# A change to a kernel

A Trainium2 kernel in raw Bass. Each change is traced through the code before it is run; then its result is given, and at the end why.

## The inputs

The reference program's inputs, by name, type and shape:

~~~text
x: float32 [8, 64, 224, 224]
L0_conv_W_id: float32 [64, 64, 3, 3]
L0_conv_b_id: float32 [64]
L0_conv_W_dl: float32 [64, 64]
L0_conv_b_dl: float32 [64]
L0_conv_W_al: float32 [64, 64]
L0_conv_b_al: float32 [64]
L0_conv_W1_low: float32 [4, 64]
L0_conv_W2_low: float32 [64, 4]
L0_conv_W_dh: float32 [192, 192]
L0_conv_b_dh: float32 [192]
L0_conv_W_ah: float32 [192, 192]
L0_conv_b_ah: float32 [192]
L0_conv_W1_high: float32 [12, 192]
L0_conv_W2_high: float32 [192, 12]
L0_conv_W_enc: float32 [64, 256, 3, 3]
L0_conv_b_enc: float32 [64]
~~~

## The kernel

This version passes the check below. Parts that the changes do not touch are left out, as marked.

~~~python
from contextlib import ExitStack
import numpy as np
import concourse.bass as bass
from concourse import mybir
ALU = mybir.AluOpType
ACT = mybir.ActivationFunctionType
AX = mybir.AxisListType
F32 = mybir.dt.float32
F16 = mybir.dt.float16
B, C, H, W = 8, 64, 224, 224
HW = H * W
G = 32
P = 128
HALF = H // 2
EPS = 1e-5
TAPS = 9
WP = W + 2
R = 8
NB = HALF // R
# ... lines 20 to 31 stand in the diff
SROWS = H + 2 + ER
CG = 8
DEC_LO = [-0.07576571478927333, -0.02963552764599851, 0.49761866763201545, 0.8037387518059161,
          0.29785779560527736, -0.09921954357684722, -0.012603967262037833, 0.0322231006040427]
DEC_HI = [-0.0322231006040427, -0.012603967262037833, 0.09921954357684722, 0.29785779560527736,
          -0.8037387518059161, 0.49761866763201545, 0.02963552764599851, -0.07576571478927333]
MX = [0, 0, 6, 0, 0, 1, 1, 4, 5, 1, 3, 0, 0, 0, 3, 2]
MY = [0, 1, 0, 5, 2, 0, 2, 0, 0, 6, 0, 4, 6, 3, 5, 2]
NK = len(MX)
# ... lines 41 to 43 left out
NG = 2 * NF
NS1 = 2 * H + NG
SUBBAND = [1, 2, 3]
def constants():
    def circulant(taps, dil):
        m = np.zeros((H, H))
        for k, f in enumerate(taps):
# ... lines 51 to 66 left out
    partner = np.zeros((P, 3, P))
    for p in range(P):
        for k, q in enumerate((p ^ 1, p ^ C, p ^ 1 ^ C)):
            partner[q, k, p] = 1.0
# ... lines 71 to 78 left out
    inside = np.zeros((TAPS, H + ER, W), np.float16)
    for t in range(TAPS):
        dy, dx = t // 3 - 1, t % 3 - 1
        inside[t, max(0, -dy):H - max(0, dy), max(0, -dx):W - max(0, dx)] = 1.0
    f = np.float32
    return {
        "fh": fh.reshape(2, HALF, NS1).transpose(1, 0, 2).astype(f),
        "fw": np.stack([fw_hi, fw_lo], 1).reshape(2, HALF, 2, 2 * W).transpose(1, 0, 2, 3),
        "gw": moved.reshape(2, HALF, NG).transpose(1, 0, 2).astype(f),
        "of_mean": of_mean.astype(f),
        "partner": partner.astype(f),
# ... lines 90 to 92 left out
        "inside": inside.reshape(TAPS, (H + ER) * W),
    }
def conv_preact(nc, t, out):
    x = t["x"]
    scratch = nc.dram_tensor("row_filtered", (2, HALF, SROWS, 2 * P), F16, kind="Internal").ap()
    with ExitStack() as top:
        def sb(stack, name, shape, dt=F32):
            return stack.enter_context(nc.sbuf_tensor(name, shape, dt))
        def sem(stack, name):
# ... lines 102 to 108 stand in the diff
        gmean = sb(top, "gmean", [P, 1])
        dev = sb(top, "dev", [P, 4])
        dev2 = sb(top, "dev2", [P, 4])
        gvar = sb(top, "gvar", [P, 1])
        mhalf = sb(top, "mhalf", [P, 1])
        root = sb(top, "root", [P, 1])
        newt = sb(top, "newt", [P, 2])
        norm = sb(top, "norm", [P, 2])
        w_hi = sb(top, "w_hi", [P, TAPS, C], F16)
        w_lo = [sb(top, f"w_lo{s}", [P, 6, C], F16) for s in range(2)]
        w_max = sb(top, "w_max", [P, 1])
        b_id = sb(top, "b_id", [P, 1])
        def combine(dve, chain, base, ps):
            def step(n, ins):
                ins.then_inc(chain, 1)
                dve.wait_ge(chain, base + n)
            step(1, dve.tensor_copy(quad[:, 1:4, :], ps))
            step(2, dve.tensor_copy(quad[:, 0, :], mv[:, :]))
            step(3, dve.tensor_reduce(gsum[:, 0:1], quad[:, :, 0], AX.X, ALU.add))
            step(4, dve.tensor_scalar(gmean[:, :], gsum[:, 0:1], 0.25, None, ALU.mult))
            step(5, dve.tensor_scalar(dev[:, :], quad[:, :, 0], gmean[:, 0:1], None, ALU.subtract))
            step(6, dve.tensor_tensor(dev2[:, :], dev[:, :], dev[:, :], ALU.mult))
            step(7, dve.tensor_tensor(dev[:, :], dev2[:, :], quad[:, :, 1], ALU.add))
            step(8, dve.tensor_reduce(gsum[:, 1:2], dev[:, :], AX.X, ALU.add))
        def commit(dve, chain, base):
            def step(n, ins):
                ins.then_inc(chain, 1)
                dve.wait_ge(chain, base + n)
            step(1, dve.tensor_tensor(newt[:, 0:1], root[:, :], root[:, :], ALU.mult))
            step(2, dve.tensor_tensor(newt[:, 1:2], newt[:, 0:1], gvar[:, :], ALU.mult))
            step(3, dve.tensor_scalar(newt[:, 0:1], newt[:, 1:2], -0.5, 1.5, ALU.mult, ALU.add))
            step(4, dve.tensor_tensor(norm[:, 0:1], root[:, :], newt[:, 0:1], ALU.mult))
            step(5, dve.scalar_tensor_tensor(norm[:, 1:2], gmean[:, :], -1.0, norm[:, 0:1],
                                             ALU.mult, ALU.mult))
        with ExitStack() as s1:
            CR = 14
            NCH = HALF // CR
            xc = [sb(s1, f"xc{i}", [P, CR * W]) for i in range(2)]
            w32 = sb(s1, "w32", [P, TAPS, C])
            wn = sb(s1, "wn", [P, TAPS, C])
            wl = sb(s1, "wl", [P, TAPS, C], F16)
# ... lines 150 to 154 left out
            aggregated = sem(s1, "aggregated")
            partners_done = sem(s1, "partners_done")
            chain1 = sem(s1, "chain1")
            mhalf_set = sem(s1, "mhalf_set")
            var_ready = sem(s1, "var_ready")
            root_ready = sem(s1, "root_ready")
# ... lines 161 to 163 left out
            with nc.Block() as block:
                @block.sync
                def _(sp):
                    sp.dma_start(partner[:, :, :], t["partner"]).then_inc(consts_in, 16)
                    for s in range(2):
                        sp.dma_start(w32[C * s:C * s + C, :, :], t["w_id"]).then_inc(consts_in, 16)
                        sp.dma_start(b_id[C * s:C * s + C, :], t["b_id"]).then_inc(consts_in, 16)
                    with sp.Fori(0, NCH // 2) as i:
                        for n in range(2):
                            sp.wait_ge(chunk_used, 2 * i + n + 1)
                            for s in range(2):
                                src = x[0, :, bass.ds(s * HALF + (2 * i + n) * CR, CR), :]
                                sp.dma_start(xc[n][C * s:C * s + C, :],
                                             src.rearrange("c h w -> c (h w)")).then_inc(chunk_in[n], 16)
                @block.vector
                def _(dve):
                    def step(n, ins):
                        ins.then_inc(wchain, 1)
                        dve.wait_ge(wchain, n)
                    dve.memset(mhalf[:, :], -0.5).then_inc(mhalf_set, 1)
                    dve.memset(winv[:, :], 0.0).then_inc(chunk_used, 2)
                    dve.wait_ge(chunk_used, 2)
                    for s in range(2):
                        dve.memset(w_lo[s][:, :, :], 0.0).then_inc(mhalf_set, 1)
# ... lines 188 to 192 left out
                    step(1, dve.tensor_scalar(w_max[:, :], wmx[:, 1:2], 1e-30, None, ALU.max))
                    step(2, dve.reciprocal(winv[:, :], w_max[:, :]))
                    step(3, dve.tensor_scalar(wn[:, :, :], w32[:, :, :], winv[:, 0:1], None, ALU.mult))
                    step(4, dve.tensor_copy(w_hi[:, :, :], wn[:, :, :]))
                    step(5, dve.tensor_tensor(wl[:, :, :], wn[:, :, :], w_hi[:, :, :], ALU.subtract))
# ... lines 198 to 205 left out
                    with dve.Fori(0, NCH // 2) as i:
                        for n in range(2):
                            dve.wait_ge(chunk_in[n], 32 * i + 32)
                            for k in range(per):
                                ins = dve.bn_stats(
                                    records[:, bass.ds((2 * i + n) * per + k, 1), :].rearrange("p a b -> p (a b)"),
                                    xc[n][:, k * NT:k * NT + NT])
                            ins.then_inc(chunk_used, 1)
                    dve.wait_ge(chunk_used, NCH + 2)
                    dve.bn_aggr(mv[:, :], records[:, :, :].rearrange("p a b -> p (a b)")).then_inc(aggregated, 1)
                    dve.wait_ge(partners_done, 1)
                    combine(dve, chain1, 0, psum[7][:, 0:6].rearrange("p (a b) -> p a b", a=3))
                    dve.tensor_scalar(gvar[:, :], gsum[:, 1:2], 0.25, EPS, ALU.mult, ALU.add).then_inc(var_ready, 1)
                    dve.wait_ge(root_ready, 1)
                    commit(dve, chain1, 8)
                @block.tensor
                def _(pe):
                    pe.wait_ge(consts_in, 80)
                    pe.wait_ge(aggregated, 1)
                    for k in range(3):
                        mm = pe.matmul(psum[7][:, 2 * k:2 * k + 2], partner[:, k, :], mv[:, :], start=True, stop=True)
                    mm.then_inc(partners_done, 1)
                @block.gpsimd
                def _(pool):
                    pool.wait_ge(wmax_part, 1)
                    pool.partition_all_reduce(wmx[:, 1:2], wmx[:, 0:1], P, bass.bass_isa.ReduceOp.max).then_inc(wmax_all, 1)
                    pool.wait_ge(mhalf_set, 1)
                    pool.wait_ge(var_ready, 1)
                    pool.tensor_tensor(root[:, :], gvar[:, :], mhalf[:, :], ALU.pow).then_inc(root_ready, 1)
# ... lines 235 to 237 left out
        with ExitStack() as pre:
# ... lines 239 to 241 left out
            with ExitStack() as s2:
                xg = [sb(s2, f"xg{i}", [HALF, 2, CG, HALF]) for i in range(2)]
                rows = sb(s2, "rows", [HALF, H, 2, 2, C], F16)
# ... lines 245 to 262 left out
                with nc.Block() as block:
                    @block.sync
                    def _(sp):
                        sp.dma_start(fh[:, :, :], t["fh"]).then_inc(fh_in, 16)
                        sp.dma_start(ident[:, :], t["ident"]).then_inc(fh_in, 16)
                        sp.wait_ge(zrow_ready, 1)
                        for wc in range(2):
                            sp.dma_start(scratch[wc, :, 0, :], zrow[:, 0:2 * P]).then_inc(zeros_out, 16)
                            sp.dma_start(scratch[wc, :, H + 1:SROWS, :].rearrange("w r e -> w (r e)"),
                                         zrow[:, :]).then_inc(zeros_out, 16)
                        for k in range(2 * NGR):
                            wc, g = k // NGR, k % NGR
                            if k >= 2:
                                sp.wait_ge(product, CG * (k - 1))
                            for hc in range(2):
                                src = x[0, g * CG:g * CG + CG, hc * HALF:hc * HALF + HALF, wc * HALF:wc * HALF + HALF]
                                sp.dma_start(xg[k % 2][:, hc, :, :], src.rearrange("c h w -> h c w"))\
                                  .then_inc(group_in[k % 2], 16)
                        sp.wait_ge(zeros_out, 64)
                    @block.tensor
                    def _(pe):
# ... lines 284 to 288 left out
                        for wc in range(2):
                            with pe.Fori(0, NGR // 2) as i:
                                for n in range(2):
                                    g = wc * NGR + 2 * i + n
                                    pe.wait_ge(group_in[n], 32 * (wc * (NGR // 2) + i) + 32)
                                    for c in range(CG):
                                        pe.wait_ge(scaled, CG * g + c + 1)
                                        for hc in range(2):
                                            mm = pe.matmul(psum[c][0:HALF, 0:NS1], xg[n][:, hc, c, :], fh[:, hc, :],
                                                           start=(hc == 0), stop=(hc == 1))
                                        mm.then_inc(product, 1)
                    @block.scalar
                    def _(act):
                        act.wait_ge(row_ready, 3)
                        for wc in range(2):
                            with act.Fori(0, NGR // 2) as i:
                                for n in range(2):
                                    g = wc * NGR + 2 * i + n
                                    for c in range(CG):
# ... lines 308 to 310 left out
                                        for p in range(2):
                                            act.activation(tmp[:, c % 4, p * H:p * H + H], psum[c][0:HALF, p * H:p * H + H],
                                                           ACT.Identity, scale=norm_row[0:HALF, 0, ch],
                                                           bias=norm_row[0:HALF, 1 + p, ch])
                                        act.activation(
                                            u_sum[:, wc, ch, :].rearrange("p a b -> p (a b)"), psum[c][0:HALF, 2 * H:NS1],
                                            ACT.Identity).then_inc(scaled, 1)
# ... lines 318 to 349 left out
                    def _(pool):
                        for wc in range(2):
                            pool.wait_ge(split, C * (wc + 1) + 4)
                            pool.dma_start(scratch[wc, :, 1:H + 1, :].rearrange("w r e -> w (r e)"),
                                           rows[:, :, :, :, :].rearrange("w r k p c -> w (r k p c)")).then_inc(rows_out, 16)
                        pool.wait_ge(rows_out, 32)
            with ExitStack() as s3:
# ... lines 357 to 395 left out
                HN = TAPS * C // 2
                with nc.Block() as block:
                    @block.sync
                    def _(sp):
                        for n in names:
                            sp.dma_start(c3[n][(slice(None),) * len(t[n].shape)], t[n]).then_inc(in3, 16)
                        sp.wait_ge(brow_ready, 2)
                        sp.dma_start(b32[0:TAPS, :], brow[0:1, :].rearrange("a (t e) -> a t e", t=TAPS)).then_inc(b32_in, 16)
                    @block.tensor
                    def _(pe):
                        pe.wait_ge(in3, 16 * len(names))
                        for u in range(NG):
                            for wc in range(2):
                                mm = pe.matmul(psum[0][0:C, u * NG:u * NG + NG], u_sum[:, wc, :, u], c3["gw"][:, wc, :],
                                               start=(wc == 0), stop=(wc == 1))
                        mm.then_inc(t_done, 1)
                        pe.wait_ge(s_ready, 1)
                        pe.matmul(psum[1][0:C, 0:NK], c3["wd_low"][:, :], sk[:, 0, :], start=True, stop=True)
                        for g in range(2):
                            for j in range(3):
                                mm = pe.matmul(psum[1][0:96, NK * (1 + g):NK * (2 + g)],
                                               c3["wd_high"][:, j, 96 * g:96 * g + 96], sk[:, SUBBAND[j], :],
                                               start=(j == 0), stop=(j == 2))
                        mm.then_inc(y_done, 1)
                        pe.wait_ge(y_ready, 1)
                        pe.matmul(psum[2][0:4, 0:1], c3["w1_low"][:, :], y[0:C, 0:1], start=True, stop=True)
                        for g in range(2):
                            mm = pe.matmul(psum[2][0:12, 1:2], c3["w1_high"][:, g, :], y[:, 1 + g:2 + g],
                                           start=(g == 0), stop=(g == 1))
                        mm.then_inc(z_done, 1)
                        pe.wait_ge(z_ready, 2)
                        pe.matmul(psum[3][0:C, 0:1], c3["w2_low"][:, :], z[0:4, 0:1], start=True, stop=True)
                        for g in range(2):
                            mm = pe.matmul(psum[3][0:96, 1 + g:2 + g], c3["w2_high"][:, 96 * g:96 * g + 96], z[0:12, 1:2],
                                           start=True, stop=True)
                        mm.then_inc(sc_done, 1)
                        pe.wait_ge(was_ready, 6)
                        for sw in range(2):
                            for n in range(2):
                                ps = psum[4 + 2 * sw + n]
                                cols = slice(n * HN, n * HN + HN)
                                for sh in range(2):
# ... lines 438 to 442 left out
                                    for g in range(2):
                                        pe.matmul(o, was_high[:, g, C * (sub - 1):C * sub], c3["enc_high"][:, g, cols],
                                                  start=(g == 0), stop=(g == 1))
                        for n in range(2):
                            cols = slice(n * HN, n * HN + HN)
                            o = psum[n][0:1, 0:HN]
                            pe.matmul(o, bs[0:C, 0:1], c3["enc_low"][:, cols], start=True, stop=False)
                            for g in range(2):
                                mm = pe.matmul(o, bs[:, 1 + g:2 + g], c3["enc_high"][:, g, cols], start=False, stop=(g == 1))
                        mm.then_inc(e_done, 1)
# ... lines 453 to 458 left out
                    def _(dve):
                        count = [0]
                        def step(ins):
                            count[0] += 1
                            ins.then_inc(dch, 1)
# ... lines 464 to 471 left out
                        step(dve.tensor_scalar(tn[:, :], tc[:, :], norm[0:C, 0:1], None, ALU.mult))
                        tv = tn[:, :].rearrange("c (a u b v) -> c a u b v", a=2, u=NF, b=2)
                        so = sk[:, :, :].rearrange("c (a b) k -> c a b k", a=2)
                        for k in range(NK):
                            ins = dve.tensor_copy(so[:, :, :, k], tv[:, :, MX[k], :, MY[k]])
                        count[0] += 1
                        ins.then_inc(dch, 1)
# ... lines 479 to 500 left out
                        for sw in range(2):
                            for n in range(2):
                                ins = dve.tensor_copy(e32[:, sw, n * HN:n * HN + HN], psum[4 + 2 * sw + n][:, 0:HN])
                        step(ins)
# ... lines 505 to 521 left out
                        wv = [w[:, :, :, :].rearrange("p s t e -> p (s t) e") for w in weff]
                        step(dve.tensor_copy(wv[0], ev))
                        step(dve.tensor_copy(bw[0][:, :], bn[:, :]))
                        step(dve.tensor_tensor(wv[1], ev, wv[0], ALU.subtract))
                        step(dve.tensor_tensor(bw[1][:, :], bn[:, :], bw[0][:, :], ALU.subtract))
                    @block.gpsimd
                    def _(pool):
                        pool.wait_ge(emax_part, 1)
                        pool.partition_all_reduce(emx[:, 3:4], emx[:, 2:3], P, bass.bass_isa.ReduceOp.max)\
# ... lines 531 to 537 stand in the diff
        fw = sb(s4, "fw", [HALF, 2, 2, 2 * W], F16)
        s_in = [sb(s4, f"s_in{i}", [HALF, 2, 2, ER, 2 * P], F16) for i in range(2)]
        s_halo = sb(s4, "s_halo", [HALF, 2, 2, 2, 2 * P], F16)
        d = [sb(s4, f"d{i}", [P, 4, EH, 2, WP], F16) for i in range(2)]
        inside = [sb(s4, f"inside{i}", [P, 2, ER * W], F16) for i in range(2)]
        lin = sb(s4, "lin", [P, 2, NT])
        leak = sb(s4, "leak", [P, 2, NT])
        fw_in = sem(s4, "fw_in")
        halo_in = sem(s4, "halo_in")
# ... lines 547 to 558 left out
        with nc.Block() as block:
            @block.sync
            def _(sp):
                def load(buf, row0, n, signal):
                    for wc in range(2):
                        for s in range(2):
                            sp.dma_start(buf[:, wc, s, :, :].rearrange("w r e -> w (r e)"),
                                         scratch[wc, :, bass.ds(row0 + HALF * s, n), :].rearrange("w r e -> w (r e)"))\
                              .then_inc(signal, 16)
                sp.dma_start(fw[:, :, :, :], t["fw"]).then_inc(fw_in, 16)
                load(s_halo, 0, 2, halo_in)
                load(s_in[0], 2, ER, step_in[0])
                def load_inside(n, step):
                    for s in range(2):
                        sp.dma_start(inside[n][0:TAPS, s, :], t["inside"][:, bass.ds((ER * step + HALF * s) * W, ER * W)])\
                          .then_inc(inside_in[n], 16)
                sp.wait_ge(pads_set, 6)
                load_inside(0, 0)
                with sp.Fori(0, NE // 2) as i:
                    for n in range(2):
                        step = 2 * i + n
                        m = (n + 1) % 2
                        sp.wait_ge(gen_done, FIRST + 8 * step)
                        load(s_in[m], ER * (step + 1) + 2, ER, step_in[m])
                        sp.wait_ge(conv_done, 2 * step + 1)
                        load_inside(m, step + 1)
                sp.wait_ge(inside_in[0], 32 * (NE // 2 + 1))
            @block.tensor
            def _(pe):
                def gen(tile, lhs):
                    k = 0
                    for wc in range(2):
                        for a, b in ((0, 0), (0, 1), (1, 0)):
                            mm = pe.matmul(psum[tile % 4][:, 0:NT], lhs[:, wc, P * a:P * a + P], fw[:, wc, b, :],
                                           start=(k == 0), stop=(k == 5))
                            k += 1
                    mm.then_inc(gen_done, 1)
                def conv(step, n, q):
                    o = psum[4 + 2 * n + q]
                    pieces = [(weff[a][:, sw, 3 * ky + kx, :], b, ky, kx, sw)
                              for a, b in ((0, 0), (0, 1), (1, 0)) for sw in range(2) for ky in range(3) for kx in range(3)]
                    for k, (w, b, ky, kx, sw) in enumerate(pieces):
                        for s in range(2):
                            pe.matmul(o[C * s:C * s + C, 0:NT], w,
                                      d[n][:, 2 * s + b, 2 * q + ky:2 * q + ky + 2, sw, kx:kx + W], start=(k == 0), stop=False)
                    for a in range(2):
                        for s in range(2):
                            mm = pe.matmul(o[C * s:C * s + C, 0:NT], bw[a][:, :],
                                           inside[n][:, s, 2 * q * W:2 * q * W + NT], start=False, stop=(a == 1))
                    mm.then_inc(conv_done, 1)
# ... lines 609 to 617 left out
                with pe.Fori(0, NE // 2) as i:
                    for n in range(2):
# ... lines 620 to 629 left out
                        for q in range(2):
                            conv(step, n, q)
            @block.scalar
            def _(act):
                def hi(tile, k, slot, s, r):
                    act.wait_ge(gen_done, tile + 1)
                    act.copy(d[slot][:, 2 * s, r, :, 1:1 + W], psum[k % 4][:, 0:NT].rearrange("p (a w) -> p a w", a=2))\
# ... lines 637 to 640 left out
                with act.Fori(0, NE // 2) as i:
                    for n in range(2):
# ... lines 643 to 647 left out
                        for q in range(2):
                            act.wait_ge(conv_done, 2 * step + q + 2)
                            act.wait_ge(leak_done, 2 * step + q + 1)
                            act.activation(lin[:, q, :], psum[4 + 2 * n + q][:, 0:NT], ACT.Identity, scale=e_max[:, 0:1])\
                               .then_inc(lin_done, 1)
            @block.vector
            def _(dve):
                def lo(tile, k, slot, s, r):
                    dve.wait_ge(hi_done, tile + 1)
                    dve.tensor_tensor(d[slot][:, 2 * s + 1, r, :, 1:1 + W], psum[k % 4][:, 0:NT].rearrange("p (a w) -> p a w", a=2),
                                      d[slot][:, 2 * s, r, :, 1:1 + W], ALU.subtract).then_inc(lo_done, 1)
                for n in range(2):
                    dv = d[n][:, :, :, :, :].rearrange("p a r s w -> p (a r s) w")
                    dve.memset(dv[:, :, 0:1], 0.0).then_inc(pads_set, 1)
                    dve.memset(dv[:, :, WP - 1:WP], 0.0).then_inc(pads_set, 1)
                    dve.memset(inside[n][:, :, :], 0.0).then_inc(pads_set, 1)
                for k, counter in enumerate((conv_done, carried, leak_done, map_done)):
# ... lines 665 to 671 left out
                with dve.Fori(0, NE // 2) as i:
                    for n in range(2):
# ... lines 674 to 677 left out
                        dve.tensor_copy(d[m][:, :, 0:2, :, :].rearrange("p a r s w -> p a (r s w)"),
                                        d[n][:, :, ER:EH, :, :].rearrange("p a r s w -> p a (r s w)")).then_inc(carried, 1)
                        for k in range(8):
                            lo(FIRST + 8 * step + k, k, m, k % 2, 2 + k // 2)
                        for q in range(2):
                            dve.wait_ge(lin_done, 2 * step + q + 1)
                            dve.wait_ge(map_done, 2 * step + q + 1)
                            dve.scalar_tensor_tensor(leak[:, q, :], lin[:, q, :], 0.01, lin[:, q, :], ALU.mult, ALU.max)\
                               .then_inc(leak_done, 1)
# ... lines 687 to 699 stand in the diff
        x_free = [sem(s5, f"x_free{i}") for i in range(XS)]
        stat_in = [sem(s5, f"stat_in{i}") for i in range(2)]
        stat_used = sem(s5, "stat_used")
        tiles = sem(s5, "tiles")
        act_prep = sem(s5, "act_prep")
        dve_prep = sem(s5, "dve_prep")
        split_edge = sem(s5, "split_edge")
# ... lines 707 to 712 stand in the diff
        partners_done = sem(s5, "partners_done5")
        var_ready = sem(s5, "var_ready5")
# ... lines 715 to 730 stand in the diff
                        lo_row, hi_row = 0, RH
                        if kind == TOP and s == 0:
                            lo_row = 1
                        if kind == BOTTOM and s == 1:
                            hi_row = RH - 1
                        rows = hi_row - lo_row
# ... lines 737 to 789 stand in the diff
                    dve.tensor_copy(next_[p][1][dn, 0:RH - 1, :], same[p][1][dn, 0:RH - 1, :])
                    dve.wait_ge(act_prep, 5 * n + 4)
                    nv = xn[:, :].rearrange("p (r w) -> p r w", w=W)
                    dve.tensor_tensor(same[p][0][dn, :, 1:1 + W], nv[up, :, :], same[p][0][up, :, 1:1 + W], ALU.subtract)
                    last = dve.tensor_tensor(same[p][1][up, :, 1:1 + W], nv[dn, :, :], same[p][1][dn, :, 1:1 + W], ALU.subtract)
                    if kind != IN:
                        last.then_inc(split_edge, 1)
                        dve.wait_ge(act_prep, 5 * n + 6)
                        dve.wait_ge(split_edge, 2 * i + (1 if kind == BOTTOM else 2))
                        if kind == TOP:
                            dve.memset(same[p][0][:, 0, :], 0.0)
                            last = dve.memset(next_[p][0][up, 0, :], 0.0)
                        else:
# ... lines 803 to 824 stand in the diff
                            last = dve.memset(buf[:, :, :], 0.0)
                    last.then_inc(tiles, PAIRS)
                dve.wait_ge(tiles, 2 * PAIRS)
# ... lines 828 to 861 stand in the diff
                    pe.wait_ge(act_prep, 5 * n + 6)
                    pe.wait_ge(dve_prep, n + 2)
                    pe.wait_ge(evac, PAIRS * n + 1)
                    for q in range(PAIRS):
                        if q == PAIRS - 1 and last_tile_waits is not None:
                            pe.wait_ge(*last_tile_waits)
                        o = psum[PAIRS * p + q]
                        y = 2 * q
                        for k in range(15):
                            for s in range(2):
                                if k < 9:
                                    ky, kx = k // 3, k % 3
                                    w, v, r = w_hi[:, k, :], same[p][s], y + ky
                                else:
                                    kx = (k - 9) % 3
                                    w, v, r = w_lo[s][:, k - 9, :], next_[p][s], y + (k >= 12)
                                mm = pe.matmul(o[C * s:C * s + C, 0:NT], w, v[:, r:r + 2, kx:kx + W],
# ... lines 879 to 897 stand in the diff
                    v = xs[slot][:, W:(R + 1) * W]
                    for q in range(PAIRS):
                        pool.wait_ge(evac, PAIRS * n + PAIRS + q + 2)
                        pool.tensor_tensor(v[:, q * NT:q * NT + NT], stage[:, q, :], v[:, q * NT:q * NT + NT], ALU.add)\
                            .then_inc(added, 1)
                    pool.wait_ge(added, 3 * PAIRS + PAIRS * n)
                    for s in range(2):
                        dst = out[bass.ds(i, 1), :, bass.ds(HALF * s + R * band, R), :]
                        pool.dma_start(dst.rearrange("a c h w -> (a c) (h w)"), v[C * s:C * s + C, :]).then_inc(x_free[slot], 16)
                for s in range(XS):
                    for h in range(2):
                        pool.dma_start(xs[s][C * h:C * h + C, :], x[0, :, 0:RH, :].rearrange("c h w -> c (h w)"))\
                            .then_inc(x_free[s], 16)
                pool.memset(stage[:, :, :], 0.0).then_inc(added, 2 * PAIRS)
                pool.wait_ge(added, 2 * PAIRS)
                with pool.Fori(0, B) as i:
# ... lines 914 to 927 stand in the diff
    a = {k.replace("L0_conv_", ""): np.asarray(v) for k, v in inputs.items()}
    r1 = C // 16
    def columns(low, high):
        m = np.zeros((96, 3), np.float32)
        m[:C, 0], m[:, 1], m[:, 2] = low, high[:96], high[96:]
        return m
    enc = a["W_enc"].transpose(1, 2, 3, 0).reshape(4 * C, TAPS * C)
    arrays = dict(
# ... lines 936 to 943 left out
        w1_high=a["W1_high"].T.reshape(2, 96, 3 * r1).transpose(1, 0, 2),
# ... lines 945 to 955 left out
    tensors = {k[3:]: nc.dram_tensor(k, v.shape, mybir.dt.from_np(v.dtype), kind="ExternalInput").ap()
               for k, v in arrays.items()}
    out = nc.dram_tensor("out", (B, C, H, W), F32, kind="ExternalOutput").ap()
# ... lines 959 to 961 left out
~~~

## The check

Each version is built for the chip and then run in the instruction-level simulator with its race detector on. The run must end, and the outputs must be finite and agree with the reference within bounds. A version can fail by a data race, a semaphore race, a deadlock, NaN or inf, wrong values, a read of memory that it has not written, or a refusal by the build. The simulator fills memory that was never written with NaN and refuses most reads of bytes that still belong to an earlier tile. The race detector takes semaphore waits and drains, with what follows from them, as order. Queue order serves between TensorE's matmuls and transposes, except in the row-tile case below; on another engine it does not order a compute instruction's write after an earlier compute instruction's read, whatever the distance. It also counts as data races, when nothing orders them, two engines on one PSUM bank and 32-partition quadrant, reads included; two matmuls from different row tiles of one tiling mode into one bank and quadrant; and two Pool instructions in which different Q7 cores both read or both write the same 16 partitions, the cores being counted from each operand's start partition. A wait on an engine's compute instruction covers its earlier compute instructions. Most reads of SBUF or PSUM bytes last written under another tensor's name are refused, padding included.

## Change 1, to the kernel above

~~~diff
--- before.py
+++ after.py
@@ -20,12 +20,18 @@
 RH = R + 2
 PAIRS = R // 2
 NT = 2 * W
-XS = 4
-INNER = 3
-SR_EDGE = 2
-SR_IN = 6
-SC = SR_IN * W
-NSTAT = HALF // 2
+XS = 5
+TURN = 6
+INNER = (NB - 2) // TURN
+SC_EDGE = NT
+SC = 9 * W // 4
+CPB = 6
+SB = 4
+CPT = CPB * SB
+CPI = 2 + CPT * INNER
+NREC = HALF // 2
+NSTAT = 2 + CPT * INNER
+assert 2 * SC_EDGE + CPT * INNER * SC == HALF * W
 ER = 4
 NE = HALF // ER
 EH = ER + 2
@@ -102,7 +108,7 @@
             return stack.enter_context(nc.semaphore(name))
         psum = [top.enter_context(nc.psum_tensor(f"ps{i}", [P, 512], F32)) for i in range(8)]
         partner = sb(top, "partner", [P, 3, P])
-        records = sb(top, "records", [P, NSTAT, 6])
+        records = sb(top, "records", [P, NREC, 6])
         mv = sb(top, "mv", [P, 2])
         quad = sb(top, "quad", [P, 4, 2])
         gsum = sb(top, "gsum", [P, 2])
@@ -531,7 +537,7 @@
                             .then_inc(emax_all, 1)
         e_map = sb(top, "e_map", [P, HALF * W])
         encoder(nc, t, scratch, psum, sb, sem, weff, bw, e_max, b_id, e_map)
-        main(nc, x, out, psum, sb, sem, e_map, partner, records, mv, quad, gsum, gvar, mhalf, root, norm, newt, w_hi, w_lo,
+        main(nc, x, out, psum, sb, sem, e_map, partner, records, mv, quad, dev2, gsum, gvar, mhalf, root, norm, newt, w_hi, w_lo,
              w_max, combine, commit)
 def encoder(nc, t, scratch, psum, sb, sem, weff, bw, e_max, b_id, e_map):
     with ExitStack() as s4:
@@ -687,13 +693,14 @@
                             dve.wait_ge(leak_done, 2 * step + q + 2)
                             dve.tensor_scalar(e_map[:, bass.ds((ER * step + 2 * q) * W, NT)], leak[:, q, :], b_id[:, 0:1], None,
                                               ALU.add).then_inc(map_done, 1)
-def main(nc, x, out, psum, sb, sem, e_map, partner, records, mv, quad, gsum, gvar, mhalf, root, norm, newt, w_hi, w_lo,
+def main(nc, x, out, psum, sb, sem, e_map, partner, records, mv, quad, dev2, gsum, gvar, mhalf, root, norm, newt, w_hi, w_lo,
          w_max, combine, commit):
     with ExitStack() as s5:
         xs = [sb(s5, f"xs{i}", [P, RH * W]) for i in range(XS)]
         xn = sb(s5, "xn", [P, RH * W])
+        norm_now = sb(s5, "norm_now", [P, 2])
         same = [[sb(s5, f"same{i}{s}", [P, RH, WP], F16) for s in range(2)] for i in range(2)]
-        next_ = [[sb(s5, f"next{i}{s}", [P, RH, WP], F16) for s in range(2)] for i in range(2)]
+        next_ = [[sb(s5, f"next{i}{s}", [P, RH - 1, WP], F16) for s in range(2)] for i in range(2)]
         stage = sb(s5, "stage", [P, PAIRS, NT])
         sx = [sb(s5, f"sx{i}", [P, SC]) for i in range(2)]
         x_in = [sem(s5, f"x_in{i}") for i in range(XS)]
@@ -707,6 +714,7 @@
         evac = sem(s5, "evac")
         added = sem(s5, "added")
         normed = sem(s5, "normed")
+        norm_taken = sem(s5, "norm_taken")
         chain = sem(s5, "chain")
         commits = sem(s5, "commits")
         aggregated = sem(s5, "aggregated5")
@@ -715,16 +723,18 @@
         root_ready = sem(s5, "root_ready5")
         TOP, BOTTOM, IN = range(3)
         def edge(i):
-            return [(NB * i, 2, BOTTOM, NB - 1), (NB * i + 1, 3, TOP, 0)]
+            return [(NB * i, 3, BOTTOM, NB - 1), (NB * i + 1, 4, TOP, 0)]
         def inner(i, it, j):
-            return NB * i + 2 + 4 * it + j, j, IN, 1 + 4 * it + j
-        def uses(i, it, slot, kind):
-            return (INNER + 1) * i + (0 if kind != IN else 1 + it) if slot >= 2 else INNER * i + it
+            return NB * i + 2 + TURN * it + j, j % 3, IN, 1 + TURN * it + j
+        def uses(i, it, j, kind):
+            return i if kind != IN else 2 * INNER * i + 2 * it + j // 3
+        def parity(kind, j):
+            return j % 2 if kind == IN else 1 - kind
         with nc.Block() as block:
             @block.sync
             def _(sp):
-                def load(i, it, n, slot, kind, band):
-                    u = uses(i, it, slot, kind)
+                def load(i, it, j, n, slot, kind, band):
+                    u = uses(i, it, j, kind)
                     top_row = band * R if isinstance(band, int) else sp.snap(band * R)
                     sp.wait_ge(x_free[slot], 32 * u + 32)
                     for s in (1, 0):
@@ -737,53 +747,53 @@
                         src = x[bass.ds(i, 1), :, bass.ds(HALF * s + top_row - 1 + lo_row, rows), :]
                         sp.dma_start(xs[slot][C * s:C * s + C, lo_row * W:hi_row * W],
                                      src.rearrange("a c h w -> (a c) (h w)")).then_inc(x_in[slot], 16)
-                def load_stats(nxt, k, row0, rows):
+                def load_stats(nxt, k, m, col0, cols):
                     sp.wait_ge(stat_used, k + 1)
                     for s in range(2):
-                        src = x[bass.ds(nxt, 1), :, bass.ds(HALF * s + row0, rows), :]
-                        sp.dma_start(sx[row0_slot[0]][C * s:C * s + C, 0:rows * W],
-                                     src.rearrange("a c h w -> (a c) (h w)")).then_inc(stat_in[row0_slot[0]], 16)
-                    row0_slot[0] ^= 1
-                row0_slot = [0]
+                        src = x[bass.ds(nxt, 1), :, HALF * s:HALF * s + HALF, :].rearrange("a c h w -> (a c) (h w)")
+                        sp.dma_start(sx[m][C * s:C * s + C, 0:cols], src[:, bass.ds(col0, cols)]).then_inc(stat_in[m], 16)
                 with sp.Fori(0, B) as i:
                     nxt = sp.snap((i + 1) % B)
-                    for k, (n, slot, kind, band) in enumerate(edge(i)):
-                        load(i, 0, n, slot, kind, band)
-                        load_stats(nxt, 20 * i + k, SR_EDGE * k, SR_EDGE)
+                    for k, e in enumerate(edge(i)):
+                        load(i, 0, 0, *e)
+                        load_stats(nxt, CPI * i + k, k, SC_EDGE * k, SC_EDGE)
                     with sp.Fori(0, INNER) as it:
-                        for j in range(4):
-                            load(i, it, *inner(i, it, j))
-                            for c in range(2 * j, 2 * j + 2) if j < 3 else ():
-                                load_stats(nxt, 20 * i + 2 + 6 * it + c, 2 * SR_EDGE + SR_IN * (6 * it + c), SR_IN)
+                        for j in range(TURN):
+                            load(i, it, j, *inner(i, it, j))
+                            for c in range(CPB * j, CPB * j + CPB) if j < SB else ():
+                                load_stats(nxt, CPI * i + 2 + CPT * it + c, c % 2, 2 * SC_EDGE + SC * (CPT * it + c), SC)
             @block.scalar
             def _(act):
-                def prep(n, slot, kind, band, i, it):
-                    p = 0 if slot % 2 == 0 else 1
-                    u = uses(i, it, slot, kind)
+                def prep(i, it, j, n, slot, kind, band):
+                    p = parity(kind, j)
+                    u = uses(i, it, j, kind)
                     act.wait_ge(x_in[slot], 32 * u + 32)
                     act.wait_ge(tiles, PAIRS * n + PAIRS)
                     v = xs[slot][:, :].rearrange("p (r w) -> p r w", w=W)
                     def part(dst, lanes, r0, r1):
-                        return act.activation(dst, v[lanes, r0:r1, :], ACT.Identity, scale=norm[lanes, 0:1], bias=norm[lanes, 1:2])
+                        return act.activation(dst, v[lanes, r0:r1, :], ACT.Identity, scale=norm_now[lanes, 0:1],
+                                              bias=norm_now[lanes, 1:2])
                     up, dn = slice(0, C), slice(C, P)
                     part(same[p][0][up, :, 1:1 + W], up, 0, RH).then_inc(act_prep, 1)
                     part(same[p][1][dn, :, 1:1 + W], dn, 0, RH).then_inc(act_prep, 1)
                     act.wait_ge(dve_prep, n + 1)
-                    act.activation(xn[:, :], xs[slot][:, :], ACT.Identity, scale=norm[:, 0:1], bias=norm[:, 1:2]).then_inc(act_prep, 1)
+                    act.activation(xn[:, :], xs[slot][:, :], ACT.Identity, scale=norm_now[:, 0:1], bias=norm_now[:, 1:2]).then_inc(act_prep, 1)
                     part(next_[p][0][dn, 0:RH - 1, 1:1 + W], up, 1, RH).then_inc(act_prep, 1)
                     part(next_[p][1][up, 0:RH - 1, 1:1 + W], dn, 1, RH).then_inc(act_prep, 1)
                 with act.Fori(0, B) as i:
-                    act.wait_ge(normed, i + 1)
+                    act.wait_ge(normed, INNER * i + 1)
+                    act.wait_ge(act_prep, 5 * NB * i + 1)
+                    act.copy(norm_now[:, :], norm[:, :]).then_inc(norm_taken, 1)
+                    act.wait_ge(norm_taken, i + 1)
                     for e in edge(i):
-                        prep(*e, i, 0)
+                        prep(i, 0, 0, *e)
                     with act.Fori(0, INNER) as it:
-                        for j in range(4):
-                            prep(*inner(i, it, j), i, it)
+                        for j in range(TURN):
+                            prep(i, it, j, *inner(i, it, j))
             @block.vector
             def _(dve):
                 up, dn = slice(0, C), slice(C, P)
-                def prep(n, slot, kind, i):
-                    p = slot % 2
+                def prep(n, p, kind, i):
                     dve.wait_ge(tiles, PAIRS * n + PAIRS)
                     dve.wait_ge(act_prep, 5 * n + 3)
                     dve.tensor_copy(next_[p][0][up, 0:RH - 1, :], same[p][0][up, 0:RH - 1, :])
@@ -803,22 +813,17 @@
                             dve.memset(same[p][1][:, RH - 1, :], 0.0)
                             last = dve.memset(next_[p][1][up, RH - 2, :], 0.0)
                     last.then_inc(dve_prep, 1)
-                def read_out(n, slot, band, parity):
+                def read_out(n, band, p):
                     for q in range(PAIRS):
                         dve.wait_ge(tiles, PAIRS * n + PAIRS + q + 1)
                         dve.wait_ge(added, PAIRS * n + q + 1)
-                        dve.scalar_tensor_tensor(stage[:, q, :], psum[PAIRS * parity + q][:, 0:NT], w_max[:, 0:1],
+                        dve.scalar_tensor_tensor(stage[:, q, :], psum[PAIRS * p + q][:, 0:NT], w_max[:, 0:1],
                                                  e_map[:, bass.ds((band * R + 2 * q) * W, NT)], ALU.mult, ALU.add)\
                            .then_inc(evac, 1)
-                def take_stats(turn, rec0, rows):
-                    m = slot_s[0]
+                def take_stats(m, turn, rec, cols):
                     dve.wait_ge(stat_in[m], 32 * turn + 32)
-                    for r in range(rows // 2):
-                        ins = dve.bn_stats(records[:, bass.ds(rec0 + r, 1), :].rearrange("p a b -> p (a b)"),
-                                           sx[m][:, r * NT:r * NT + NT])
-                    ins.then_inc(stat_used, 1)
-                    slot_s[0] ^= 1
-                slot_s = [0]
+                    dve.bn_stats(records[:, bass.ds(rec, 1), :].rearrange("p a b -> p (a b)"), sx[m][:, 0:cols])\
+                       .then_inc(stat_used, 1)
                 for p in range(2):
                     for s in range(2):
                         for buf in (same[p][s], next_[p][s]):
@@ -828,34 +833,37 @@
                 dve.memset(newt[:, 0:1], 0.0).then_inc(stat_used, 2)
                 for k, counter in enumerate((dve_prep, act_prep, root_ready, evac)):
                     dve.memset(quad[:, k, :], 0.0).then_inc(counter, 1)
+                dve.memset(dev2[:, 0:1], 0.0).then_inc(normed, 1)
                 dve.wait_ge(stat_used, 2)
                 dve.wait_ge(evac, 1)
                 with dve.Fori(0, B) as i:
-                    dve.wait_ge(act_prep, 5 * NB * i + 1)
-                    dve.wait_ge(root_ready, INNER * i + 1)
-                    commit(dve, commits, 5 * i)
-                    dve.tensor_copy(gsum[:, 0:1], norm[:, 0:1]).then_inc(normed, 1)
                     for k, (n, slot, kind, band) in enumerate(edge(i)):
-                        prep(n, slot, kind, i)
-                        take_stats(10 * i, k * SR_EDGE // 2, SR_EDGE)
-                        read_out(n, slot - 1, NB - 2 if k == 0 else NB - 1, (slot - 1) % 2)
+                        prep(n, k, kind, i)
+                        take_stats(k, CPI // 2 * i, k, SC_EDGE)
+                        read_out(n, NB - 2 if k == 0 else NB - 1, 1 - k)
                     with dve.Fori(0, INNER) as it:
-                        for j in range(4):
+                        for j in range(TURN):
                             n, slot, kind, band = inner(i, it, j)
-                            if j == 3:
-                                dve.wait_ge(stat_used, 20 * i + 2 + 6 * it + 6 + 2)
-                            prep(n, slot, kind, i)
-                            if j == 3:
-                                dve.bn_aggr(mv[:, :], records[:, :, :].rearrange("p a b -> p (a b)")).then_inc(aggregated, 1)
-                            for c in range(2 * j, 2 * j + 2) if j < 3 else ():
-                                take_stats(10 * i + 1 + 3 * it + c // 2, 2 + 3 * (6 * it + c), SR_IN)
-                            read_out(n, slot - 1, band - 1, (slot - 1) % 2)
-                            if j == 3:
-                                dve.wait_ge(partners_done, INNER * i + it + 1)
-                                dve.wait_ge(root_ready, INNER * i + it + 1)
-                                combine(dve, chain, 8 * (INNER * i + it), psum[7][:, NT:NT + 6].rearrange("p (a b) -> p a b", a=3))
+                            turn = INNER * i + it
+                            if j == SB:
+                                dve.wait_ge(stat_used, CPI * i + 2 + CPT * it + CPT + 2)
+                            prep(n, j % 2, kind, i)
+                            if j == SB:
+                                dve.bn_aggr(mv[:, :], records[:, 0:NSTAT, :].rearrange("p a b -> p (a b)")).then_inc(aggregated, 1)
+                            if j == SB + 1:
+                                dve.wait_ge(root_ready, turn + 2)
+                                dve.wait_ge(norm_taken, i + 1)
+                                commit(dve, commits, 5 * turn)
+                                dve.tensor_copy(gsum[:, 0:1], norm[:, 0:1]).then_inc(normed, 1)
+                            for c in range(CPB * j, CPB * j + CPB) if j < SB else ():
+                                take_stats(c % 2, CPI // 2 * i + 1 + CPT // 2 * it + c // 2, 2 + CPT * it + c, SC)
+                            read_out(n, band - 1, 1 - j % 2)
+                            if j == SB:
+                                dve.wait_ge(partners_done, turn + 1)
+                                dve.wait_ge(root_ready, turn + 1)
+                                combine(dve, chain, 8 * turn, psum[3][:, NT:NT + 6].rearrange("p (a b) -> p a b", a=3))
                                 dve.tensor_scalar(gvar[:, :], gsum[:, 1:2], 0.25, EPS, ALU.mult, ALU.add).then_inc(var_ready, 1)
-                read_out(NB * B, 3, NB - 2, 1)
+                read_out(NB * B, NB - 2, 1)
             @block.tensor
             def _(pe):
                 def conv(n, p, last_tile_waits=None):
@@ -879,19 +887,20 @@
                                                start=(k == 0), stop=(k == 14))
                         mm.then_inc(tiles, 1)
                 with pe.Fori(0, B) as i:
-                    for n, slot, kind, band in edge(i):
-                        conv(n, slot % 2)
+                    for k, (n, slot, kind, band) in enumerate(edge(i)):
+                        conv(n, k)
                     with pe.Fori(0, INNER) as it:
-                        for j in range(4):
+                        for j in range(TURN):
                             n, slot, kind, band = inner(i, it, j)
-                            if j == 3:
+                            turn = INNER * i + it
+                            if j == SB:
                                 pe.wait_ge(evac, PAIRS * n + 1)
-                                pe.wait_ge(aggregated, INNER * i + it + 1)
+                                pe.wait_ge(aggregated, turn + 1)
                                 for k in range(3):
-                                    mm = pe.matmul(psum[7][:, NT + 2 * k:NT + 2 * k + 2], partner[:, k, :], mv[:, :],
+                                    mm = pe.matmul(psum[3][:, NT + 2 * k:NT + 2 * k + 2], partner[:, k, :], mv[:, :],
                                                    start=True, stop=True)
                                 mm.then_inc(partners_done, 1)
-                            conv(n, slot % 2, (var_ready, INNER * i + it + 1) if j == 3 else None)
+                            conv(n, j % 2, (var_ready, turn + 1) if j == SB else None)
             @block.gpsimd
             def _(pool):
                 def finish(n, slot, band, i):
@@ -914,14 +923,14 @@
                     for n, slot, kind, band in edge(i):
                         finish(n, slot, band, i)
                     with pool.Fori(0, INNER) as it:
-                        for j in range(4):
+                        for j in range(TURN):
                             n, slot, kind, band = inner(i, it, j)
                             finish(n, slot, band, i)
-                            if j == 2:
+                            if j == SB - 1:
                                 pool.wait_ge(var_ready, INNER * i + it + 1)
                                 pool.tensor_tensor(root[:, :], gvar[:, :], mhalf[:, :], ALU.pow).then_inc(root_ready, 1)
                 for s in range(XS):
-                    pool.wait_ge(x_free[s], 32 * (B * (INNER + (s >= 2)) + 1))
+                    pool.wait_ge(x_free[s], 32 * (B * (2 * INNER if s < 3 else 1) + 1))
 def kernel(**inputs):
     import concourse.bacc as bacc
     from concourse.bass_utils import run_bass_kernel_spmd
~~~

### Trace

1. Hunks in order.
 - Constants: XS 5, TURN 6, INNER (14-2)/6 = 2, SC 504, CPT 24, CPI 50, NREC 56, NSTAT 50. The assert gives 896 + 48*504 = 25088 = 112*224.
 - `records` gets NREC rows. `dev2` is passed to `main`.
 - `norm_now` and semaphore `norm_taken` are new. `next_` drops to 9 rows. `xs` has five slots and `sx` is smaller.
 - `edge`, `inner`, `uses` and `parity` are renumbered.
 - Sync: stat chunks are addressed by column.
 - Scalar: copies `norm` to `norm_now` and normalises with the copy.
 - Vector: explicit parities, one `bn_stats` per chunk, aggregate and combine at j = 4, commit at j = 5, initial `normed` increment.
 - Tensor: partner matmuls move to `psum[3]` at j = 4.
 - Pool: `pow` after j = 3, new final counts.

2. Space, in bytes per partition. e_map 100352, xs 44800, xn 8960, same 18080, next_ 4*9*226*2 = 16272, stage 7168, sx 4032: 199664. Top: partner 1536, records 1344, w_hi 1152, w_lo 1536 give 205232. The small tensors take a few hundred at most. weff and bw, whose allocation is left out, have uses implying about 4608 + 256. That is near 210.3 KB against about 212,800. The old main part was 98880 and the new one is 99320, so growth is 440 bytes, inside a margin of about 2.5 KB.

3. Does anything reach row 9 of `next_`? Scalar and vector write `0:RH - 1`, rows 0 to 8. The bottom memset writes row `RH - 2` = 8. The conv reads `r:r + 2` with r at most 6 + 1, so rows 7 and 8. No access leaves the tensor.

4. Slots and parities. Image i has n = 14i (slot 3, bottom, band 13), 14i+1 (slot 4, top, band 0), then 14i+2+6it+j in slots j%3, bands 1 to 12. `parity` gives 1-1 = 0 for bottom and 1-0 = 1 for top, matching vector's and tensor's k. Inner gives j%2, and n has that parity. `read_out` uses the opposite parity: k=0 band 12 parity 1; k=1 band 13 parity 0; first inner call band 0 parity 1; final call band 12 parity 1. All match the previous band.

5. Slot counts. An inner slot has uses 4i+2it+j//3: 0,1,2,3 in image 0, 4 to 7 in image 1. An edge slot has use i. `x_free` starts at 32 from two initial DMAs, so use u waits for 32u+32, and each finish adds 32. The last waits are 32*(8*4+1) and 32*(8+1), which agree. The edge loads skip a row of one half; the initial pool DMAs now fill all five slots in full, so that row is written under its own name.

6. Can three inner slots deadlock? Load N needs finish(N-3), whose last evac wait is 4(N-3)+9, reached by the vector call N-2 (evac starts at 1, plus 4 a call). That call's stat chunks are issued by sync before load N. The last chunk of turn N-1 waits only for the chunk two before it, after prep(N-1), whose x load is earlier still. The cycle does not form.

7. Stat chunks. Chunk k waits `stat_used` >= k+1; the counter is 2 plus those consumed, so chunk k-2 is done. Index 50i+2+24it+c has the parity of c, matching `c % 2`; edges 50i and 50i+1 match m = 0,1. Turns: edge 25i; inner 25i+1+12it+c//2. For i=0, it=1, c=23 the turn is 24 and the record is 49; next image's edge turn is 25. Columns end at 896+504*48 = 25088. Each chunk's read width equals its DMA width, so no stale `sx` column is read. Two dynamic slices are stacked on x around a rearrange; the merged dims are contiguous, though the builder's handling is not printed.

8. Records. At j=4 the wait is 50i+2+24it+24+2, which equals all chunks through j=3 plus the initial 2. At it=0 of image 0 rows 26 to 49 still hold the preamble's records: NREC is 56 = 8 chunks times 7, so rows 0 to 49 were written and are finite. That intermediate statistic is replaced at it=1 before scalar takes it. Would `bn_aggr` weigh 448 and 504 element records properly? The Trainium skill does not say; six-value records plausibly carry counts, and even unweighted the shift would be slight.

9. PSUM at j=4. Tensor waits evac 4n+1, so call n-1 has read band n-2 from bank 3. The partner matmuls write `psum[3]` columns 448 to 453, inside 512. The vector call then reads banks 4 to 7, and `combine` reads bank 3 after `partners_done`. Meanwhile conv writes banks 0 to 2; q=3 waits on `(var_ready, turn + 1)`, raised after combine. The start flag clears bits over the whole bank, as the Trainium skill's PSUM page states, but no group is open there. Bank 3 never has two engines at once.

10. Chain of the statistic. Combine waits `root_ready` >= turn+1, covering the previous `pow` read of gvar. Pool finishes j=3 (needs read_out of j=4, issued before combine), then waits `var_ready` and runs `pow`, making root_ready turn+2. Commit at j=5 waits exactly that. The stage wait for call j=5 needs finish(j=3), already done. Pool's finish(j=4) needs call j=5's read_out, which follows commit, while `pow` is already behind it. No circle.

11. Norm hand-over. `normed` starts at 1 through the dev2 memset, then rises once per turn: image 0 waits 1, image 1 waits 3, after turns 0 and 1. Image 0 uses the preamble's committed norm. Could the it=0 commit of image i overwrite norm before the copy? `dve.wait_ge(norm_taken, i + 1)` blocks it. At it=1 that wait is already met, correctly, since scalar has its copy. The copy to `norm_now` waits act_prep 70i+1, which covers every activation of the former image, and `norm_taken` is waited before the first read.

12. Vector against itself. The gsum copy reads norm; the next commit rewrites norm only after its own `commits` waits, which cover earlier vector instructions. Commit bases 5*turn and combine bases 8*turn follow each other without gaps. Later `bn_stats` rewrites of records come after combine's waits, covering `bn_aggr`. The next mv write follows the earlier `partners_done` wait, covering tensor's read. The dev2 memset is likewise long before combine.

13. Weighing. No counter, bank or slot fault was found. The riskiest new access is scalar's copy of `norm` beside the twice-per-image commit; `dve.wait_ge(norm_taken, i + 1)` together with `act.wait_ge(normed, INNER * i + 1)` closes it. What remains is the builder's view of the stacked dynamic slices and the space margin. The forecast is a pass.

Verdict before the run: it passes the check (chance of passing: 85 in 100).

### Result

The version passed the check.

## Why change 1 passed

A near version failed with a data race:

~~~text
RaceCondition: Single-core race (core 0)
WRITE(norm_now) without proper synchronization with prior op READ(norm_now) which is Activation instruction #748, but this WRITE is only synchronized with Activation instructions through #747.
Prior Instruction I-4558 : ACT Activation out=[dt.float16@next10_set+130177:[[2034, 64], [226, 9], [1, 224]]] in=[dt.float32@xs2_set+224:[[2240, 64], [1, 2016]], dt.float32@norm_now_set+1:[[2, 64], [1, 1]], dt.float32@norm_now_set:[[2, 64], [1, 1]], 0] func=ActivationFunctionType.Identity  update:S[act_prep]++1
[cut]
~~~

From that version to this one:

~~~diff
--- before.py
+++ after.py
@@ -783,4 +783,5 @@
                 with act.Fori(0, B) as i:
                     act.wait_ge(normed, INNER * i + 1)
+                    act.wait_ge(act_prep, 5 * NB * i + 1)
                     act.copy(norm_now[:, :], norm[:, :]).then_inc(norm_taken, 1)
                     act.wait_ge(norm_taken, i + 1)
~~~

The easiest place to break was the reuse of `norm_now`: ScalarE rewrites it at each image start after its own activations have read it. By the check's rule, queue order outside TensorE does not order a compute instruction's write after an earlier compute instruction's read; a wait or an explicit drain must.

`act.wait_ge(act_prep, 5 * NB * i + 1)` supplies it. `act_prep` starts at 1 and gains 5 per band, so 70i+1 means all 14i earlier bands' activations are done.

The near version had only `act.wait_ge(normed, INNER * i + 1)`. That increment follows VectorE's `prep` at j = 5, which for an inner band waits at most for `5 * n + 4`. Counting from 1, this is the band's third activation, the one writing `xn`. The fourth and fifth remain uncovered. The message fits: #748 reads `xs2` and writes `next10` with nine rows. That is slot 2, parity 1, the fourth activation of a j = 5 band, and the write is ordered only through #747.

The earlier kernel had no `norm_now`; VectorE's own `act_prep` wait stood before `commit`, guarding `norm`. In the other direction, `dve.wait_ge(norm_taken, i + 1)` keeps the next commit behind the copy. The near run does not test that line. What the missing wait would do on a chip is not run.

The trace in hindsight. Step 11 decided it: it counted 70i+1 as covering the former image's activations before the copy, exactly the wait missing from the near version. Step 13 ranked the `norm` copy against `commit` as riskiest, the other side of the same hand-over. Step 2 estimated `weff` and `bw` from their uses, step 7 left the stacked slices to the builder, and step 8 guessed at the weighting in `bn_aggr`. The pass shows that space sufficed, the slices were accepted, and the records gave values within bounds; it does not show how `bn_aggr` weighs them.

To carry over. When a change adds a per-image copy that an engine rewrites after its own reads, count whether a semaphore wait before the rewrite covers the last of those reads; a wait through another engine may stop a few instructions short.
